# A change to a kernel

A Trainium2 kernel in raw Bass. Each change is traced through the code before it is run; then its result is given, and at the end why.

## The inputs

The reference program's inputs, by name, type and shape:

~~~text
x: float32 [8, 100, 512]
ctx_2048: float32 [8, 361, 512]
mask_BxSxS2_ff0: float32 [8, 100, 361]
L0_xattn_decay: float32 []
L0_xattn_W_in: float32 [512, 512]
L0_xattn_b_in: float32 [512]
L0_xattn_W_out: float32 [512, 512]
L0_xattn_b_out: float32 [512]
L0_xattn_gamma: float32 [512]
L0_xattn_beta: float32 [512]
L0_ffn_w1: float32 [2048, 512]
L0_ffn_w2: float32 [512, 2048]
L0_ffn_gamma: float32 [512]
L1_xattn_wq: float32 [512, 512]
L1_xattn_bq: float32 [512]
L1_xattn_wk: float32 [512, 512]
L1_xattn_bk: float32 [512]
L1_xattn_wv: float32 [512, 512]
L1_xattn_bv: float32 [512]
L1_xattn_wo: float32 [512, 512]
L1_xattn_bo: float32 [512]
L1_ffn_gate_w: float32 [8, 512]
L1_ffn_gate_b: float32 [8]
L1_ffn_bias: float32 [8]
L1_ffn_w1: float32 [8, 352, 512]
L1_ffn_b1: float32 [8, 352]
L1_ffn_w2: float32 [8, 512, 352]
L1_ffn_b2: float32 [8, 512]
~~~

## The kernel

This version passes the check below. Parts that the changes do not touch are left out, as marked.

~~~python
from contextlib import ExitStack
import concourse.bass as bass
from concourse import mybir
ALU = mybir.AluOpType
ACT = mybir.ActivationFunctionType
AX = mybir.AxisListType
F32 = mybir.dt.float32
F32R = mybir.dt.float32r
BF16 = mybir.dt.bfloat16
FP8 = mybir.dt.float8e4
I32 = mybir.dt.int32
B, S, D = 8, 100, 512
T = 361
P = 128
KC = D // P
NT = 3
TC = -(-T // NT)
# ... lines 18 to 24 stand in the diff
WP = D * FF // P // NW
E, EH = 8, 352
EC = 118
# ... lines 28 to 35 left out
def block_kernel(nc, x, ctxT, mask, decay, win, b_in, wout, b_out, gamma0, beta0, w1, w2, gammaf,
                 wq, bq, wk, bk, wv, bv, wo, bo, gate_w, gate_b, gate_bias, ew1, eb1, ew2, out):
    with ExitStack() as whole:
        def sb(stack, name, shape, dt=F32):
            return stack.enter_context(nc.sbuf_tensor(name, shape, dt))
        sems = {}
        def sem(name):
            if name not in sems:
# ... lines 44 to 52 stand in the diff
        slots_in = nc.dram_tensor("slots_in", [NBLK * P, ZW], F32, kind="Internal").ap()
        sums_out = nc.dram_tensor("sums_out", [B * S + P, D], F32, kind="Internal").ap()
        swo_dram = nc.dram_tensor("wo_scales", [D], F32, kind="Internal").ap()
        CT = sb(whole, "CT", [P, B, KC * TP])
        VS = sb(whole, "VS", [P, B * NT * VW])
        XR = sb(whole, "XR", [P, B, D])
        ident = sb(whole, "ident", [P, P])
        identb = sb(whole, "identb", [P, P], BF16)
        ones = sb(whole, "ones", [P, P])
        before = sb(whole, "before", [P, P])
        zeros = sb(whole, "zeros", [P, ZW // 2])
        cols = sb(whole, "cols", [P, 48])
        ps = whole.enter_context(nc.psum_tensor("ps", [P, 8, 512], F32))
        def vs(b):
            return VS[:, bass.ds(b * (NT * VW), NT * VW)]
# ... lines 68 to 93 left out
        cw, krow = h[:, 0:TP], h[:, TP:2 * TP]
        junk = [h[:, (2 + i) * TP:(2 + i) * TP + T] for i in range(3)]
        summ, boutB = xq[0:B, :], y[0:B, :]
        a.close()
        def stage(i):
            at = 2 * NT * VW + (i % NW) * WP
            return VS[:, at:at + WP]
        bb = ExitStack()
        staging = ExitStack()
# ... lines 103 to 116 stand in the diff
        oQT = sb(bb, "oQT", [P, KC, S], BF16)
        g2 = sb(bb, "g2", [P, D])
        xq2b = sb(bb, "xq2b", [P, D], BF16)
        xq2T = oQT
        xbo = sb(bb, "xbo", [P, D])
        y2 = sb(bb, "y2", [P, D])
        sxB = sb(bb, "sxB", [P, S])
        t1 = sb(bb, "qt", [P, KC, S])
        swqB, bqB = sb(bb, "swqB", [P, KC, S]), sb(bb, "bqB", [P, KC, S])
        bvB, boB, swoB = sb(bb, "bvB", [P, D]), sb(bb, "boB", [P, D]), sb(bb, "swoB", [P, D])
        wqT = sb(bb, "wqT", [P, 2, KC, D], BF16)
        wsm = sb(bb, "wsm", [P, 4, 2, KC])
        bqS = sb(bb, "bqS", [P, KC])
        st6b, mvb = sb(bb, "st6b", [P, 6]), sb(bb, "mvb", [P, 2])
        tb = sb(bb, "tb", [P, 24])
        rinv = sb(bb, "rinv", [P, HEADS])
        bb.close()
        cc = ExitStack()
        z, zT = sb(cc, "z", [P, B, ZW]), sb(cc, "zT", [P, 2, KC, S])
        st6c, mvc = sb(cc, "st6c", [P, B, 6]), sb(cc, "mvc", [P, B, 2])
        rsc = sb(cc, "rsc", [P, 2, B])
        gwT, gbB = sb(cc, "gwT", [P, KC, E]), sb(cc, "gbB", [P, 2, E])
        sc, sc2, cand = (sb(cc, n_, [P, B, E]) for n_ in ("sc", "sc2", "cand"))
        hot = sb(cc, "hot", [P, 3, B, E])
        best = sb(cc, "best", [P, 2, B])
        first_ = sb(cc, "first", [P, 2, B])
# ... lines 143 to 158 left out
        def batches(eng, body):
            body(0, 0, 0, True, False)
            with eng.Fori(0, B // 2 - 1) as it:
                body(it * 2 + 1, 1, it, False, False)
                body(it * 2 + 2, 0, it + 1, False, False)
            body(B - 1, 1, B // 2 - 1, False, True)
# ... lines 165 to 175 left out
        def block_expert(engine, s):
            return nc.values_load(blk_x[0:1, bass.ds(s, 1)], engines=[engine], min_val=0, max_val=E - 1,
                                  skip_runtime_bounds_check_because="it is a count held to E - 1 when made")
        def chain(eng, name, per):
            class Chain:
                def turn(self, t):
                    self.base, self.k = t * per, 0
                def __call__(self, ins, by_itself=False):
                    self.k += 1
                    ins.then_inc(sem(name), 1)
                    if by_itself:
                        alone(eng, (name, self.base + self.k))
                    else:
                        eng.wait_ge(sem(name), self.base + self.k)
# ... lines 190 to 208 stand in the diff
            eng.sem_inc(sem("gone_on"), 1)
        block = whole.enter_context(nc.Block())
        @block.sync
        def _(sp):
# ... lines 213 to 215 left out
            sp.dma_start(CT[:, 0, :], ctxT[0]).then_inc(sem("ctx_in0"), 16)
# ... lines 217 to 220 left out
            for b in range(1, B):
                sp.dma_start(CT[:, b, :], ctxT[b]).then_inc(sem(f"ctx_in{b}"), 16)
# ... lines 223 to 229 left out
            for t, src in ((gamma0B, gamma0), (beta0B, beta0), (gammafB, gammaf)):
                sp.dma_start(t[0:S, :], src.partition_broadcast(S)).then_inc(sem("vec_in"), 16)
# ... lines 232 to 235 left out
            for i in range(NBLK // 4):
                sp.dma_start(slots_in[i * 4 * P:(i + 1) * 4 * P].rearrange("(p r) (q c) -> p (r q) c", r=4, q=2),
                             zeros[:].unsqueeze(1).to_broadcast([P, 8, ZW // 2])).then_inc(sem("slots_zero"), 16)
# ... lines 239 to 241 left out
            with sp.Fori(0, B) as b:
                sp.wait_ge(sem("summ_used"), after(b))
                sp.dma_start(summB[0:S], summ_dram[b].partition_broadcast(S)).then_inc(sem("summ_in"), 16)
            sp.wait_ge(sem("a_done"), 4)
            sp.dma_start(wst[:, 0], wq).then_inc(sem("wqo_in"), 16)
            sp.dma_start(wst[:, 1], wo).then_inc(sem("wqo_in"), 16)
            sp.dma_start(bqS[:], bq).then_inc(sem("wqo_in"), 16)
            for t, src in ((bvB, bv), (boB, bo)):
                sp.dma_start(t[0:S, :], src.partition_broadcast(S)).then_inc(sem("bvo_in"), 16)
            sp.wait_ge(sem("wscale"), 1)
            sp.dma_start(swo_dram.rearrange("(j p) -> p j", p=P), wsm[:, 1, 1, :], allow_slow_non_contiguous=True)\
              .then_inc(sem("scratch_out"), 16)
            sp.wait_ge(sem("scratch_out"), 32)
            sp.dma_start(swoB[0:S, :], swo_dram.partition_broadcast(S)).then_inc(sem("bvo_in"), 16)
# ... lines 256 to 290 stand in the diff
            sp.dma_start(gwT[:], gate_w).then_inc(sem("c_in"), 16)
            sp.dma_start(gbB[0:S, 0, :], gate_b.partition_broadcast(S)).then_inc(sem("c_in"), 16)
            sp.dma_start(gbB[0:S, 1, :], gate_bias.partition_broadcast(S)).then_inc(sem("c_in"), 16)
# ... lines 294 to 308 left out
        def _(g):
            n = [0]
            def step(ins):
                n[0] += 1
                ins.then_inc(sem("pool_setup"), 1)
                g.wait_ge(sem("pool_setup"), n[0])
# ... lines 315 to 324 left out
            def rsqrt(dst, src, tmp, eps, tag, count, width=1):
                g.tensor_scalar(tmp, src, eps, None, ALU.add).then_inc(sem(tag + "_t"), 1)
# ... lines 327 to 332 left out
            def norms(b):
                g.wait_ge(sem("x1"), after(b))
                g.tensor_tensor(xb[0:S], XR[0:S, b, :], beta0B[0:S], ALU.add).then_inc(sem("xb"), 1)
                alone(g, ("mvA", b * 2 + 1))
                rsqrt(tk[0:S, 1:2], mv[0:S, 1:2], tk[0:S, 0:1], LN_EPS, "rsA", b * 3 + 1).then_inc(sem("rsA"), 1)
                alone(g, ("mvA", b * 2 + 2))
                rsqrt(tk[0:S, 3:4], mv[0:S, 1:2], tk[0:S, 2:3], LN_EPS, "rsA", b * 3 + 2).then_inc(sem("rsF"), 1)
                alone(g, ("rsF", b + 1))
                g.tensor_scalar(tk[0:S, 4:5], mv[0:S, 1:2], tk[0:S, 3:4], tk[0:S, 3:4], ALU.mult, ALU.mult)\
                 .then_inc(sem("msF"), 1)
                alone(g, ("msF", b + 1))
                rsqrt(tk[0:S, 6:7], tk[0:S, 4:5], tk[0:S, 5:6], RMS_EPS, "rsA", b * 3 + 3).then_inc(sem("rms"), 1)
                alone(g, ("rms", b + 1))
                g.tensor_tensor(tk[0:S, 7:8], tk[0:S, 3:4], tk[0:S, 6:7], ALU.mult).then_inc(sem("uscale"), 1)
            def body(b, last):
                alone(g, ("h_round", b + 1), ("t2", after(b * 2)))
                g.tensor_scalar(hq[0:S, FF // 2:], h[0:S, FF // 2:], -MAGIC, 1.0, ALU.add, ALU.mult)\
# ... lines 350 to 373 stand in the diff
            def with_bo(b):
                g.wait_ge(sem("x3"), after(b))
                g.tensor_tensor(xbo[0:S], XR[0:S, b, :], boB[0:S], ALU.add).then_inc(sem("xbo"), 1)
            def body(b, j, u, first, last):
                if not first:
# ... lines 379 to 386 stand in the diff
            with_bo(B - 1)
            g.wait_ge(sem("xbo"), B)
            g.tensor_copy(cols[:, 20:21], cols[:, 1:2]).then_inc(sem("b_done"), 1)
# ... lines 390 to 411 left out
            for t in range(NBLK):
# ... lines 413 to 416 left out
                g.indirect_dma_start(sums_out, bass.IndirectOffsetOnAxis(backI[:, t:t + 1], 0), yb[:, t % 2, :], None,
                                     bounds_check=B * S + P - 1, compute_op=ALU.add).then_inc(sem(f"y_out{t % 2}"), 16)
        @block.scalar
        def _(act):
# ... lines 421 to 424 left out
            act.copy(wkH[:].rearrange("p k n -> p (k n)"), stage(0)).then_inc(sem("wkvH"), 1)
            act.wait_ge(sem("stage_in1"), 16)
            act.copy(wvH[:].rearrange("p k n -> p (k n)"), stage(1)).then_inc(sem("wkvH"), 1)
            act.wait_ge(sem("consts"), 1)
            def high_context(b):
                act.copy(cxH[:].rearrange("p k t -> p (k t)"), CT[:, b, :]).then_inc(sem("cxH"), 1)
            for w in range(2):
# ... lines 432 to 443 left out
                for c in range(NW):
                    act.activation(stage(2 + c), stage(2 + c), ACT.Identity, bias=cols[:, C_MAGIC:C_MAGIC + 1],
                                   scale=wsc[:, w, 2:3]).then_inc(sem("w_round"), 1)
            def body(b, last):
                for m in range(KC):
                    if m == KC - 1:
                        act.wait_ge(sem("t1"), after(b + 1))
                        act.copy(xqT[:].rearrange("p k s -> p (k s)"), ps[:, 6, 0:KC * S // 2].bitcast(BF16))\
                           .then_inc(sem("xqT"), 1)
                    alone(act, ("k_mm", b * KC + m + 1))
                    act.activation(CT[:, b, m * TP:(m + 1) * TP], ps[:, m % 2, 0:TP], ACT.Identity,
                                   bias=biases[:, 1, m:m + 1]).then_inc(sem("k_copied"), 1)
                act.wait_ge(sem("dq1"), b + 1)
                act.wait_ge(sem("hq0"), after(b))
                act.wait_ge(sem("hq1"), after(b))
                for m in range(4):
                    act.wait_ge(sem("g1"), after(b * 4 + m + 1))
                    act.activation(h[0:S, m * 512:(m + 1) * 512], ps[0:S, 2 + m, :], ACT.Gelu,
                                   scale=tk[0:S, 12:13]).then_inc(sem("gelu"), 1)
                for half in range(2):
                    act.wait_ge(sem("t2"), after(b * 2 + 1 + half))
                    act.copy(hqT[:, half * 8:half * 8 + 8, :].rearrange("p k s -> p (k s)"),
                             ps[:, 6 + half, 0:4 * S].bitcast(BF16)).then_inc(sem("hqT0"), 1)
                if not last:
                    alone(act, ("v_mm", after((b + 1) * NT)))
                    high_context(b + 1)
            passes(act, body)
            act.wait_ge(sem("hqT0"), after(2 * B))
            act.copy(cols[:, 21:22], cols[:, 0:1]).then_inc(sem("a_done"), 1)
            act.wait_ge(sem("a_done"), 4)
            act.wait_ge(sem("wscale"), 2)
            for w in range(2):
                for j in range(KC):
                    act.activation(wst[:, w, j, :], wst[:, w, j, :], ACT.Identity, bias=cols[:, C_MAGIC:C_MAGIC + 1],
                                   scale=wsm[:, 2, w, j:j + 1]).then_inc(sem("wq_round"), 1)
# ... lines 479 to 488 stand in the diff
                   .then_inc(sem("xq2T"), 1)
            def turned_o(b):
# ... lines 491 to 522 stand in the diff
            act.wait_ge(sem("b_done"), 4)
            for b in range(B):
                act.wait_ge(sem("z_t"), b + 1)
                act.copy(zT[:, b % 2].rearrange("p k s -> p (k s)"), ps[:, b % 2, 0:KC * S]).then_inc(sem("zT"), 1)
            act.wait_ge(sem("gap"), 1)
            act.activation(gate[0:S, 1], gate[0:S, 0], ACT.Exp).then_inc(sem("gap_exp"), 1)
            def step(s, j, u):
                if started(s):
                    act.wait_ge(sem("h_turned"), s)
                    act.copy(hTe[0:EC, 1 - j].rearrange("p c s -> p (c s)"), ps[0:EC, 5 - j, 0:3 * P])\
                       .then_inc(sem("hT"), 1)
                if within(s, 0):
                    act.wait_ge(sem("h_biased"), s + 1)
                    act.activation(hs[:, j, 0:EH], hb[:, j], ACT.Silu).then_inc(sem("h_act"), 1)
                if started(s):
                    act.wait_ge(sem("y_mm"), s)
                    if s > 2:
                        act.wait_ge(sem(f"y_out{1 - j}"), 16 * ((s - 1) // 2))
                    act.wait_ge(sem("x_taken"), s)
                    act.activation(yb[:, 1 - j], ps[:, 7 - j, :], ACT.Copy, scale=share[:, s - 1:s])\
                       .then_inc(sem("y_copied"), 1)
            act.wait_ge(sem("c_setup"), 8)
            blocks(step)
        @block.tensor
# ... lines 547 to 552 stand in the diff
                pe.matmul(ps[:, 5, w * NW:(w + 1) * NW], ones[:, :], asum[:, w, :], start=True, stop=True)\
                  .then_inc(sem("pe_once"), 1)
            pe.wait_ge(sem("kvw"), KC * B)
# ... lines 556 to 569 left out
            def keys(b, m):
                if m < 2:
                    pe.wait_ge(sem("v_copied"), after(b * NT))
# ... lines 573 to 581 left out
            def values(b, c):
                if c < 2:
                    pe.wait_ge(sem("k_copied"), after(b * KC + c + 3))
                else:
                    pe.wait_ge(sem("v_copied"), after(b * NT + 1))
                n = 0
                for cx, wt in ((cxH, wvH), (cxH, wvL), (cxL, wvH)):
                    for k in range(KC):
                        mm = pe.matmul(ps[0:TC, c % 2, :], cx[:, k, c * TC:(c + 1) * TC], wt[:, k, :],
                                       start=(n == 0), stop=(n == 3 * KC - 1))
                        n += 1
                mm.then_inc(sem("v_mm"), 1)
            def body(b, last):
# ... lines 595 to 602 left out
                mm.then_inc(sem("t1"), 1)
# ... lines 604 to 614 left out
                pe.wait_ge(sem("x2"), after(b))
                for half in range(2):
# ... lines 617 to 619 left out
                    mm.then_inc(sem("t2"), 1)
# ... lines 621 to 627 left out
            pe.wait_ge(sem("x2"), after(B))
            pe.matmul(ps[:, 0, 0:1], ones[:, :], ones[:, 0:1], start=True, stop=True).then_inc(sem("a_done"), 1)
            pe.wait_ge(sem("a_done"), 4)
            for i in range(8):
                w, k = divmod(i, KC)
# ... lines 633 to 639 left out
            def turn_rows(src, name, b):
                for k in range(KC):
                    mm = pe.transpose(ps[:, 7, k * S // 2:(k + 1) * S // 2].bitcast(BF16), src[0:S, k * P:(k + 1) * P],
                                      identb[0:S, 0:S])
# ... lines 644 to 714 stand in the diff
            pe.wait_ge(sem("x3"), after(B))
            pe.matmul(ps[:, 0, 0:1], ones[:, :], ones[:, 0:1], start=True, stop=True).then_inc(sem("b_done"), 1)
            pe.wait_ge(sem("b_done"), 4)
            pe.wait_ge(sem("experts_in"), 32 * E)
            pe.wait_ge(sem("c_in"), 64)
            for b in range(B + 1):
                if b < B:
                    pe.wait_ge(sem("z"), b + 1)
                    for k in range(KC):
                        mm = pe.transpose(ps[:, b % 2, k * S:(k + 1) * S], z[0:S, b, k * P:(k + 1) * P],
                                          ident[0:S, 0:S])
# ... lines 726 to 746 left out
            def step(s, j, u):
                if within(s, 0):
                    e = block_expert(mybir.EngineType.PE, s)
                    pe.wait_ge(sem("xT"), s + 1)
                    for k in range(KC):
                        mm = pe.matmul(ps[:, 2 + j, 0:EH], xT[:, j, k, :], CT[:, e, k * EH:(k + 1) * EH],
                                       start=(k == 0), stop=(k == KC - 1))
                    mm.then_inc(sem("h_mm"), 1)
                if started(s):
                    pe.wait_ge(sem("h_act"), s)
                    for c in range(3):
                        mm = pe.transpose(ps[0:EC, 5 - j, c * P:(c + 1) * P], hs[:, 1 - j, c * EC:(c + 1) * EC], ident[:, :])
                    mm.then_inc(sem("h_turned"), 1)
                if within(s, 1):
                    turn_x(s + 1, 1 - j, u + j)
                if started(s):
                    e = block_expert(mybir.EngineType.PE, s - 1)
                    pe.wait_ge(sem("hT"), s)
                    for c in range(3):
                        mm = pe.matmul(ps[:, 7 - j, :], hTe[0:EC, 1 - j, c, :], vs(e)[0:EC, c * D:(c + 1) * D],
                                       start=(c == 0), stop=(c == 2))
                    mm.then_inc(sem("y_mm"), 1)
# ... lines 769 to 772 left out
        def _(dve):
# ... lines 774 to 791 left out
            for b in range(B):
                dve.wait_ge(sem(f"ctx_in{b}"), 16)
                for k in range(KC):
# ... lines 795 to 797 left out
                    dve.tensor_tensor_reduce(out=junk[i % 3], in0=CT[:, b, k * TP:k * TP + T], in1=cw[:, 0:T],
                                             scale=1.0, scalar=0.0, op0=ALU.mult, op1=ALU.add,
                                             accum_out=kvw[:, k, b:b + 1]).then_inc(sem("kvw"), 1)
            def w_scale(w):
# ... lines 802 to 804 left out
                dve.reciprocal(wsc[:, w, 2:3], wsc[:, w, 1:2]).then_inc(sem("w_scale"), 1)
            def ternary(w):
                dst = (w1q, w2q)[w]
# ... lines 808 to 813 left out
            dve.tensor_tensor(xm[:], ps[:, 7, 0:KC * B].rearrange("p (k b) -> p k b", k=KC),
                              biases[:, 2, :].unsqueeze(2).to_broadcast([P, KC, B]), ALU.add).then_inc(sem("xm"), 1)
# ... lines 816 to 823 left out
            dve.tensor_tensor(summ, ps[0:B, 6, :], boutB, ALU.add).then_inc(sem("summ_ready"), 1)
# ... lines 825 to 835 left out
            def rows(b):
# ... lines 837 to 839 left out
                dve.scalar_tensor_tensor(out=y[0:S], in0=xr, scalar=rs0[0:S, bass.ds(b, 1)], in1=summB[0:S],
                                         op0=ALU.mult, op1=ALU.add).then_inc(sem("summ_used"), 1)
                dve.wait_ge(sem("summ_used"), after(b + 1))
# ... lines 843 to 849 left out
                dve.scalar_tensor_tensor(out=xr, in0=xq[0:S], scalar=tk[0:S, 1:2], in1=xb[0:S],
                                         op0=ALU.mult, op1=ALU.add).then_inc(sem("x1"), 1)
            def ffn_rows(b):
# ... lines 853 to 867 left out
                dve.wait_ge(sem("t1"), after(b))
                dve.tensor_scalar(xqb[0:S], xq[0:S], MAGIC, None, ALU.subtract).then_inc(sem("xqb"), 1)
                chr_.end()
            def body(b, last):
# ... lines 872 to 883 left out
                ch(dve.reciprocal(tk[0:S, 20:21], tk[0:S, 19:20]))
                ch(dve.tensor_scalar(tk[0:S, 21:22], tk[0:S, 20:21], QMAX, None, ALU.mult))
                dve.tensor_scalar(h[0:S, FF // 2:], h[0:S, FF // 2:], tk[0:S, 21:22], MAGIC, ALU.mult, ALU.add)\
                   .then_inc(sem("h_round"), 1)
                ch(dve.tensor_scalar(h[0:S, 0:FF // 2], h[0:S, 0:FF // 2], tk[0:S, 21:22], MAGIC, ALU.mult, ALU.add))
                dve.wait_ge(sem("t2"), after(b * 2))
                dve.tensor_scalar(hq[0:S, 0:FF // 2], h[0:S, 0:FF // 2], MAGIC, None, ALU.subtract)\
                   .then_inc(sem("hq0"), 1)
                for c in range(NT):
# ... lines 893 to 901 stand in the diff
                if not last:
                    ffn_rows(b + 1)
                dve.wait_ge(sem("g2"), after(b + 1))
                dve.scalar_tensor_tensor(out=xr, in0=ps[0:S, 7, :], scalar=tk[0:S, 22:23], in1=xr,
                                         op0=ALU.mult, op1=ALU.add).then_inc(sem("x2"), 1)
# ... lines 907 to 909 left out
            passes(dve, body)
            dve.wait_ge(sem("x2"), after(B))
            dve.tensor_copy(cols[:, 22:23], cols[:, 0:1]).then_inc(sem("a_done"), 1)
            dve.wait_ge(sem("a_done"), 4)
            ch = once
            dve.wait_ge(sem("wqo_in"), 48)
# ... lines 916 to 922 left out
            dve.reciprocal(wsm[:, 2], wsm[:, 1]).then_inc(sem("wscale"), 1)
            dve.wait_ge(sem("wqo_in"), 48)
            inv = float(HD) ** -0.5
            for m in range(KC):
                dve.tensor_scalar(swqB[:, m, :], ones[:, 0:S], wsm[:, 1, 0, m:m + 1], inv, ALU.mult, ALU.mult)
                ch(dve.tensor_scalar(bqB[:, m, :], ones[:, 0:S], bqS[:, m:m + 1], inv, ALU.mult, ALU.mult))
            for i in range(8):
                dve.wait_ge(sem("wq_round"), i + 1)
                dve.tensor_scalar(wstb[:, i // KC, i % KC, :], wst[:, i // KC, i % KC, :], MAGIC, None, ALU.subtract)\
                   .then_inc(sem("wq_b"), 1)
            for i in range(1, 8, 2):
# ... lines 934 to 1021 stand in the diff
            dve.wait_ge(sem("c_in"), 64)
            dve.wait_ge(sem("c_setup"), 8)
# ... lines 1024 to 1028 left out
            for b in range(B):
                dve.tensor_scalar(z[0:S, b, 0:D], XR[0:S, b, :], mvc[0:S, b, 0:1], rsc[0:S, 1, b:b + 1],
                                  ALU.subtract, ALU.mult).then_inc(sem("z"), 1)
            dve.wait_ge(sem("logit"), B)
            def over_b(v):
                return v.unsqueeze(1).to_broadcast([S, B, E])
# ... lines 1035 to 1050 left out
            dve.tensor_tensor(hot[0:S, 2], hot[0:S, 0], hot[0:S, 1], ALU.add).then_inc(sem("hot"), 1)
            dve.tensor_tensor(gate[0:S, 0], best[0:S, 1], best[0:S, 0], ALU.subtract).then_inc(sem("gap"), 1)
# ... lines 1053 to 1058 left out
            dve.tensor_tensor(z[0:S, :, D:D + E], cand[0:S], pick[0:S], ALU.add).then_inc(sem("shares"), 1)
# ... lines 1060 to 1087 left out
            def step(s, j, u):
                if within(s, 0):
                    e = block_expert(mybir.EngineType.DVE, s)
                    take_x(s, j, e)
                    alone(dve, ("h_mm", s + 1))
                    dve.tensor_tensor(hb[:, j], ps[:, 2 + j, 0:EH], b1B[:, e, :], ALU.add).then_inc(sem("h_biased"), 1)
                if within(s, 1):
                    copy_x(s + 1, 1 - j)
# ... lines 1096 to 1149 left out
~~~

## The check

Each version is built for the chip and then run in the instruction-level simulator with its race detector on. The run must end, and the outputs must be finite and agree with the reference within bounds. A version can fail by a data race, a semaphore race, a deadlock, NaN or inf, wrong values, a read of memory that it has not written, or a refusal by the build. The simulator fills memory that was never written with NaN and refuses most reads of bytes that still belong to an earlier tile.

## Change 1, to the kernel above

~~~diff
--- before.py
+++ after.py
@@ -18,7 +18,7 @@
 TP = 364
 HEADS, HD = 16, 32
 HPC = P // HD
-VW = HEADS * (HD + 1)
+VW = HEADS * HD
 FF = 2048
 FC = FF // P
 NW = 4
@@ -44,9 +44,9 @@
                 sems[name] = whole.enter_context(nc.semaphore(name))
             return sems[name]
         credited = ("g1", "g2", "gelu", "hq0", "hq1", "hqT0", "k_copied", "oQT", "oQb",
-                    "o_norm", "summ_used", "t1", "t2", "v_copied", "v_mm", "x1", "x2", "x3",
-                    *(f"{name}{r}" for name in ("exp", "masked", "p_copied", "p_turned", "pv", "score")
-                      for r in range(2)))
+                    "o_norm", "o_back", "oT_out", "summ_used", "t1", "t2", "v_copied", "v_mm", "x1", "x2", "x3",
+                    *(f"{name}{r}" for name in ("p_copied", "p_turned") for r in range(2)),
+                    *(f"{name}{r}" for name in ("exp", "masked", "score") for r in range(HPC)))
         def after(count):
             return count + 1
         summ_dram = nc.dram_tensor("summary_rows", [B, D], F32, kind="Internal").ap()
@@ -103,14 +103,12 @@
         wst = sb(staging, "wst", [P, 2, KC, D])
         wstb = sb(staging, "wstb", [P, 2, KC, D], BF16)
         staging.close()
-        KH = sb(bb, "KH", [P, KC, TP], F32R)
-        qH, qL = sb(bb, "qH", [P, KC, S], F32R), sb(bb, "qL", [P, KC, S], F32R)
-        K3 = sb(bb, "K3", [3 * HD, HEADS, TP], F32R)
-        q3 = sb(bb, "q3", [3 * HD, HEADS, S], F32R)
+        qn = sb(bb, "qn", [P, 2, KC, S])
         maskS = sb(bb, "maskS", [P, 2, T + 1])
-        sN = sb(bb, "sN", [P, 2, TP])
-        pE = sb(bb, "pE", [P, 2, NT * TC + 1])
-        pT = sb(bb, "pT", [P, 2, NT, S])
+        sN = sb(bb, "sN", [P, HPC, TP])
+        pE = sb(bb, "pE", [P, HPC, NT * TC + 1])
+        pT = sb(bb, "pT", [P, 2 * KC, NT, S])
+        sums, oTs = sb(bb, "sums", [P, 2, HEADS]), sb(bb, "oTs", [P, KC, S])
         nmx = sb(bb, "nmx", [P, HEADS])
         oN = sb(bb, "oN", [P, D])
         oQb = sb(bb, "oQb", [P, D], BF16)
@@ -190,19 +188,16 @@
                 def end(self):
                     assert self.k == per, (name, self.k)
             return Chain()
-        def head(i):
-            return i % KC, i // KC, i % KC * HPC + i // KC
-        TURN, MIX = 2, 3
+        TURN = 2
+        def groups_mixed(groups):
+            return groups + 2
         def behind(b, i, first):
             if i >= 0:
                 return b, i
             return None if first else (b - 1, i + HEADS)
-        def turn_done(eng, name, b, r):
-            for q in range(2):
-                eng.wait_ge(sem(f"{name}{q}"), after(b * 8 + 2 * r + 2))
-        def stacked(eng, b):
+        def read_by_heads(eng, b):
             for r in range(HPC):
-                eng.wait_ge(sem(f"kq_in{r}"), (b + 1) * 96)
+                eng.wait_ge(sem(f"score{r}"), after((b + 1) * KC))
         def alone(eng, *waits):
             for name, v in waits:
                 eng.wait_ge(sem(name), v)
@@ -256,35 +251,16 @@
             for j in range(2):
                 sp.dma_start(maskS[0:S, j, 0:T], mask[j]).then_inc(sem(f"mask_in{j}"), 16)
             def expert_loads(b, j, more):
-                stacked(sp, b)
+                read_by_heads(sp, b)
                 sp.dma_start(CT[:, b, 0:KC * EH], ew1[b]).then_inc(sem("experts_in"), 16)
-                sp.wait_ge(sem("o_norm"), after(b + 1))
+                sp.wait_ge(sem("mixed"), groups_mixed((b + 1) * KC))
                 sp.dma_start(vs(b)[0:EC, 0:3 * D], ew2[b]).then_inc(sem("experts_in"), 16)
                 if more:
                     sp.wait_ge(sem("mask_used"), b + 1)
                     sp.dma_start(maskS[0:S, j, 0:T], mask[b + 2]).then_inc(sem(f"mask_in{j}"), 16)
-            def stack(dst, parts, r):
-                for i, src in enumerate(parts):
-                    sp.dma_start(dst[i * HD:(i + 1) * HD, r::HPC, :].bitcast(F32), src[r * HD:(r + 1) * HD].bitcast(F32))\
-                      .then_inc(sem(f"kq_in{r}"), 16)
-            def stack_batch(b, first):
-                low = CT[:, b, :].bitcast(F32R).rearrange("p (k t) -> p k t", k=KC)
-                sp.wait_ge(sem("kL"), b + 1)
-                for r in range(HPC):
-                    if r == HPC - 1:
-                        sp.wait_ge(sem("q_ready"), b + 1)
-                        for q in range(HPC - 1):
-                            stack(q3, (qH, qL, qH), q)
-                    if not first:
-                        turn_done(sp, "score", b - 1, r)
-                    stack(K3, (KH, KH, low), r)
-                stack(q3, (qH, qL, qH), HPC - 1)
-            stack_batch(0, True)
-            stack_batch(1, False)
             with sp.Fori(0, B // 2 - 1) as it:
                 for j in range(2):
                     expert_loads(it * 2 + j, j, True)
-                    stack_batch(it * 2 + j + 2, False)
             expert_loads(B - 2, 0, False)
             expert_loads(B - 1, 1, False)
             sp.wait_ge(sem("b_done"), 4)
@@ -350,24 +326,14 @@
                  .then_inc(sem("hq1"), 1)
                 if not last:
                     norms(b + 1)
-                g.wait_ge(sem("v_copied"), after((b + 1) * NT))
-                g.tensor_copy(vs(b)[0:TC, :].rearrange("p (c h w) -> p c h w", c=NT, h=HEADS)[:, :, :, HD],
-                              ones[0:TC, 0:NT * HEADS].rearrange("p (c h) -> p c h", c=NT))\
-                 .then_inc(sem("v_ones"), 1)
             g.wait_ge(sem("vec_in"), 64)
             norms(0)
             passes(g, body)
             g.wait_ge(sem("hq1"), after(B))
-            g.wait_ge(sem("v_ones"), B)
             g.tensor_copy(cols[:, 20:21], cols[:, 0:1]).then_inc(sem("a_done"), 1)
             g.wait_ge(sem("a_done"), 4)
-            for i in range(2):
+            for i in range(HPC):
                 g.memset(pE[0:S, i, T:NT * TC + 1], 0.0).then_inc(sem("pool_setup"), 1)
-            def low_keys(b):
-                g.wait_ge(sem("kH"), b + 1)
-                g.tensor_tensor(CT[:, b, :].bitcast(F32R), CT[:, b, :],
-                                KH[:].rearrange("p k t -> p (k t)").bitcast(F32), ALU.subtract)\
-                 .then_inc(sem("kL"), 1)
             def rstd_b(b):
                 alone(g, ("mvB", b + 1))
                 rsqrt(tb[0:S, 1:2], mvb[0:S, 1:2], tb[0:S, 0:1], LN_EPS, "rsB_t", b + 1).then_inc(sem("rsB"), 1)
@@ -379,8 +345,6 @@
                     with_bo(b - 1)
                 if not last:
                     rstd_b(b + 1)
-                    low_keys(b + 1)
-            low_keys(0)
             rstd_b(0)
             g.wait_ge(sem("bvo_in"), 48)
             batches(g, body)
@@ -479,10 +443,6 @@
             for i in range(0, 8, 2):
                 act.wait_ge(sem("wq_t"), i + 1)
                 act.copy(wqT[:, i // KC, i % KC, :], ps[:, i, 0:D // 2].bitcast(BF16)).then_inc(sem("wqT_act"), 1)
-            def high_keys(b, first):
-                if not first:
-                    stacked(act, b - 1)
-                act.copy(KH[:].rearrange("p k t -> p (k t)"), CT[:, b, :]).then_inc(sem("kH"), 1)
             def turned_x(b):
                 act.wait_ge(sem("xq2_t"), b + 1)
                 act.copy(xq2T[:].rearrange("p k s -> p (k s)"), ps[:, 7, 0:KC * S // 2].bitcast(BF16))\
@@ -491,32 +451,39 @@
                 act.wait_ge(sem("oq_t"), b + 1)
                 act.copy(oQT[:].rearrange("p k s -> p (k s)"), ps[:, 7, 0:KC * S // 2].bitcast(BF16))\
                    .then_inc(sem("oQT"), 1)
+            def copy_turned(bt, ht):
+                r, n = ht % 2, bt * 8 + ht // 2
+                act.wait_ge(sem(f"p_turned{r}"), after(n + 1))
+                act.wait_ge(sem("mixed"), groups_mixed(bt * KC + ht // HPC - 1))
+                act.copy(pT[0:TC, ht % (2 * HPC)].rearrange("p c s -> p (c s)"), ps[0:TC, 4 + r, 0:NT * S])\
+                   .then_inc(sem(f"p_copied{r}"), 1)
             def body(b, j, u, first, last):
-                for h_ in range(HEADS + (TURN if last else 0)):
-                    if h_ < HEADS:
-                        r, n = h_ % 2, b * 8 + h_ // 2
-                        act.wait_ge(sem(f"masked{r}"), after(n + 1))
-                        act.wait_ge(sem(f"p_turned{r}"), after(n))
-                        act.activation(pE[0:S, r, 0:T], sN[0:S, r, 0:T], ACT.Exp, scale=-1.0,
-                                       bias=nmx[0:S, h_:h_ + 1]).then_inc(sem(f"exp{r}"), 1)
+                for h_ in range(HEADS):
+                    g, q = h_ // HPC, h_ % HPC
+                    act.wait_ge(sem(f"masked{q}"), after(b * KC + g + 1))
+                    if not (first and g == 0):
+                        act.wait_ge(sem(f"p_turned{h_ % 2}"), after(b * 8 + h_ // 2 - 1))
+                    act.activation(pE[0:S, q, 0:T], sN[0:S, q, 0:T], ACT.Exp, scale=-1.0, bias=nmx[0:S, h_:h_ + 1],
+                                   accum_out=sums[0:S, j, h_:h_ + 1]).then_inc(sem(f"exp{q}"), 1)
                     at_turn = behind(b, h_ - TURN, first)
                     if at_turn:
-                        bt, ht = at_turn
-                        r, n = ht % 2, bt * 8 + ht // 2
-                        act.wait_ge(sem(f"p_turned{r}"), after(n + 1))
-                        act.wait_ge(sem(f"pv{r}"), after(n))
-                        act.copy(pT[0:TC, r].rearrange("p c s -> p (c s)"), ps[0:TC, 2 + r, 0:NT * S])\
-                           .then_inc(sem(f"p_copied{r}"), 1)
-                    if h_ == 5 and not last:
-                        high_keys(b + 1, False)
-                    if h_ == 6 and not last:
+                        copy_turned(*at_turn)
+                    if h_ == 1 and not last:
                         turned_x(b + 1)
-                    if h_ == 10 and not first:
+                    if h_ == 3 and not first:
+                        rows_out(b - 1)
+                    if h_ == 11 and not first:
                         turned_o(b - 1)
+            def rows_out(b):
+                act.wait_ge(sem("mixed"), groups_mixed((b + 1) * KC))
+                act.wait_ge(sem("o_back"), after(b))
+                act.copy(oTs[:].rearrange("p k s -> p (k s)"), ps[:, 6, 0:KC * S]).then_inc(sem("oT_out"), 1)
             act.wait_ge(sem("wq_t"), 8)
-            high_keys(0, True)
             turned_x(0)
             batches(act, body)
+            for ht in range(HEADS - TURN, HEADS):
+                copy_turned(B - 1, ht)
+            rows_out(B - 1)
             turned_o(B - 1)
             act.wait_ge(sem("oQT"), after(B))
             act.copy(cols[:, 21:22], cols[:, 1:2]).then_inc(sem("b_done"), 1)
@@ -547,6 +514,7 @@
         def _(pe):
             for name in credited:
                 pe.sem_inc(sem(name), 1)
+            pe.sem_inc(sem("mixed"), 2)
             pe.wait_ge(sem("consts"), 1)
             def weight_total(w):
                 pe.wait_ge(sem("abs_sum"), NW * (w + 1))
@@ -644,71 +612,85 @@
                 mm.then_inc(sem(name), 1)
             def queries(b):
                 pe.wait_ge(sem("xq2T"), b + 1)
-                pe.transpose(ps[:, 6, KC * S:(KC + 1) * S], tb[0:S, 4:5].to_broadcast([S, P]), ident[0:S, 0:S])
+                pe.transpose(ps[:, 7, KC * S:(KC + 1) * S], tb[0:S, 4:5].to_broadcast([S, P]), ident[0:S, 0:S])
                 for m in range(KC):
                     for k in range(KC):
-                        mm = pe.matmul(ps[:, 6, m * S:(m + 1) * S], wqT[:, 0, k, m * P:(m + 1) * P], xq2T[:, k, :],
+                        mm = pe.matmul(ps[:, 7, m * S:(m + 1) * S], wqT[:, 0, k, m * P:(m + 1) * P], xq2T[:, k, :],
                                        start=(k == 0), stop=(k == KC - 1))
                 mm.then_inc(sem("q_mm"), 1)
             def out_rows(b):
                 pe.wait_ge(sem("oQT"), after(b + 1))
                 for k in range(KC):
-                    mm = pe.matmul(ps[0:S, 6, :], oQT[:, k, :], wqT[:, 1, k, :], start=(k == 0), stop=(k == KC - 1))
+                    mm = pe.matmul(ps[0:S, 7, :], oQT[:, k, :], wqT[:, 1, k, :], start=(k == 0), stop=(k == KC - 1))
                 mm.then_inc(sem("wo_mm"), 1)
-            def body(b, j, u, first, last):
-                for h_ in range(HEADS + (MIX if last else 0)):
-                    if h_ < HEADS:
-                        r, n, hd = h_ % 2, b * 8 + h_ // 2, head(h_)[2]
-                        if h_ % KC == 0:
-                            pe.wait_ge(sem(f"kq_in{h_ // KC}"), (b + 1) * 96)
-                        pe.wait_ge(sem(f"masked{r}"), after(n))
-                        pe.matmul(ps[0:S, r, 0:TP], q3[:, hd, :], K3[:, hd, :], start=True, stop=True)\
-                          .then_inc(sem(f"score{r}"), 1)
-                    at_turn = behind(b, h_ - TURN, first)
-                    if at_turn and at_turn[1] < HEADS:
-                        bt, ht = at_turn
-                        r, n = ht % 2, bt * 8 + ht // 2
-                        pe.wait_ge(sem(f"exp{r}"), after(n + 1))
-                        pe.wait_ge(sem(f"p_copied{r}"), after(n))
-                        for c in range(NT):
-                            mm = pe.transpose(ps[0:TC, 2 + r, c * S:(c + 1) * S], pE[0:S, r, c * TC:(c + 1) * TC],
-                                              ident[0:S, 0:S])
-                        mm.then_inc(sem(f"p_turned{r}"), 1)
-                    at_mix = behind(b, h_ - MIX, first)
-                    if at_mix:
-                        bm, hh = at_mix
-                        r, n, hd = hh % 2, bm * 8 + hh // 2, head(hh)[2]
-                        pe.wait_ge(sem(f"p_copied{r}"), after(n + 1))
-                        if hh == 0:
-                            pe.wait_ge(sem("o_norm"), after(bm))
-                        for c in range(NT):
-                            at = c * VW + hd * (HD + 1)
-                            mm = pe.matmul(ps[0:S, 4 + hd // 8, hd % 8 * (HD + 1):(hd % 8 + 1) * (HD + 1)],
-                                           pT[0:TC, r, c, :], vs(bm)[0:TC, at:at + HD + 1],
-                                           start=(c == 0), stop=(c == NT - 1))
-                        mm.then_inc(sem(f"pv{r}"), 1)
-                    if h_ == 5 and not last:
+            def scores(b, g):
+                if g == 0:
+                    pe.wait_ge(sem("q_ready"), b + 1)
+                for r in range(HPC):
+                    pe.wait_ge(sem(f"masked{r}"), after(b * KC + g))
+                for r in range(HPC):
+                    at = slice(r * HD, (r + 1) * HD)
+                    pe.matmul(ps[0:S, r, 0:T], qn[at, b % 2, g, :], CT[at, b, g * TP:g * TP + T], start=True, stop=True)\
+                      .then_inc(sem(f"score{r}"), 1)
+            def turn_head(b, h_):
+                r, n = h_ % 2, b * 8 + h_ // 2
+                pe.wait_ge(sem(f"exp{h_ % HPC}"), after(b * KC + h_ // HPC + 1))
+                pe.wait_ge(sem(f"p_copied{r}"), after(n))
+                for c in range(NT):
+                    mm = pe.transpose(ps[0:TC, 4 + r, c * S:(c + 1) * S], pE[0:S, h_ % HPC, c * TC:(c + 1) * TC],
+                                      ident[0:S, 0:S])
+                mm.then_inc(sem(f"p_turned{r}"), 1)
+            def mix_group(b, g):
+                for r in range(2):
+                    pe.wait_ge(sem(f"p_copied{r}"), after(b * 8 + 2 * g + 2))
+                if g == 0:
+                    pe.wait_ge(sem("oT_out"), after(b))
+                for c in range(NT):
+                    for r in range(HPC):
+                        at = c * VW + (g * HPC + r) * HD
+                        mm = pe.matmul(ps[r * HD:(r + 1) * HD, 6, g * S:(g + 1) * S], vs(b)[0:TC, at:at + HD],
+                                       pT[0:TC, (g * HPC + r) % (2 * HPC), c, :], start=(c == 0), stop=(c == NT - 1))
+                mm.then_inc(sem("mixed"), 1)
+            def rows_back(b):
+                pe.wait_ge(sem("oT_out"), after(b + 1))
+                if b < B - 2:
+                    pe.wait_ge(sem("q_ready"), b + 3)
+                pe.wait_ge(sem("x3"), after(b))
+                for k in range(KC):
+                    mm = pe.transpose(ps[0:S, 7, k * P:(k + 1) * P], oTs[:, k, :], ident[:, :])
+                mm.then_inc(sem("o_back"), 1)
+            def body(b):
+                for h_ in range(HEADS):
+                    g = h_ // HPC
+                    if h_ % HPC == 0:
+                        if g < KC - 1:
+                            scores(b, g + 1)
+                        elif b < B - 1:
+                            scores(b + 1, 0)
+                    turn_head(b, h_)
+                    if h_ % HPC == 1 and b * KC + g:
+                        mix_group(*divmod(b * KC + g - 1, KC))
+                    if h_ == 0 and b < B - 1:
                         pe.wait_ge(sem("xq2b"), b + 2)
-                        if not first:
-                            pe.wait_ge(sem("oQT"), after(b - 1))
+                        pe.wait_ge(sem("x3"), after(b - 1))
                         turn_rows(xq2b, "xq2_t", b + 1)
-                    if h_ == 7 and not last:
-                        if not first:
-                            pe.wait_ge(sem("x3"), after(b - 1))
+                    if h_ == 2 and b < B - 1:
                         queries(b + 1)
-                    if h_ == 9 and not first:
-                        if not last:
-                            pe.wait_ge(sem("xq2T"), b + 2)
+                    if h_ == 4 and b:
+                        rows_back(b - 1)
+                    if h_ == 9 and b:
                         pe.wait_ge(sem("oQb"), after(b))
                         turn_rows(oQb, "oq_t", b - 1)
-                    if h_ == 11 and not first:
-                        if not last:
-                            pe.wait_ge(sem("q_ready"), b + 2)
+                    if h_ == 11 and b:
                         out_rows(b - 1)
             pe.wait_ge(sem("xq2b"), 1)
             turn_rows(xq2b, "xq2_t", 0)
             queries(0)
-            batches(pe, body)
+            scores(0, 0)
+            for b in range(B):
+                body(b)
+            mix_group(B - 1, KC - 1)
+            rows_back(B - 1)
             pe.wait_ge(sem("oQb"), after(B))
             turn_rows(oQb, "oq_t", B - 1)
             out_rows(B - 1)
@@ -893,9 +875,7 @@
                     if c == NT - 1 and not last:
                         rows(b + 1)
                     dve.wait_ge(sem("v_mm"), after(b * NT + c + 1))
-                    dve.tensor_copy(vs(b)[0:TC, c * VW:(c + 1) * VW].rearrange("p (h w) -> p h w", h=HEADS)[:, :, 0:HD],
-                                    ps[0:TC, c % 2, :].rearrange("p (h w) -> p h w", h=HEADS))\
-                       .then_inc(sem("v_copied"), 1)
+                    dve.tensor_copy(vs(b)[0:TC, c * VW:(c + 1) * VW], ps[0:TC, c % 2, :]).then_inc(sem("v_copied"), 1)
                 if not last:
                     low_context(b + 1)
                 ch(dve.tensor_scalar(tk[0:S, 22:23], tk[0:S, 19:20], wsc[0:S, 1, 1:2], 1.0 / QMAX, ALU.mult, ALU.mult))
@@ -934,88 +914,74 @@
                 dve.wait_ge(sem("wq_t"), i + 1)
                 dve.tensor_copy(wqT[:, i // KC, i % KC, :], ps[:, i, 0:D // 2].bitcast(BF16)).then_inc(sem("wqT_dve"), 1)
             dve.wait_ge(sem("bvo_in"), 48)
-            chp, chf = chain(dve, "dve_prep", 11), chain(dve, "dve_finish", 7)
+            chp, chf = chain(dve, "dve_prep", 9), chain(dve, "dve_finish", 7)
             def row_scale(ch, rows, am, scale, inv_):
                 ch(dve.tensor_reduce(am, rows, AX.X, ALU.max, apply_absolute_value=True))
                 ch(dve.tensor_scalar(scale, am, 1.0 / QMAX, 1e-8, ALU.mult, ALU.max))
                 ch(dve.reciprocal(inv_, scale))
-            def prep_stats(b):
+            def prep_stats(b, j):
                 chp.turn(b)
                 chp(dve.bn_stats(st6b[0:S], XR[0:S, b, :]), True)
                 dve.bn_aggr(mvb[0:S], st6b[0:S]).then_inc(sem("mvB"), 1)
-            def prep_norm(b):
+            def prep_norm(b, j):
                 dve.wait_ge(sem("rsB"), b + 1)
                 chp(dve.tensor_scalar(g2[0:S], XR[0:S, b, :], mvb[0:S, 0:1], tb[0:S, 1:2], ALU.subtract, ALU.mult))
-            def prep_scale(b):
+            def prep_scale(b, j):
                 row_scale(chp, g2[0:S], tb[0:S, 3:4], tb[0:S, 4:5], tb[0:S, 5:6])
-            def prep_round(b):
+            def prep_round(b, j):
                 chp(dve.tensor_scalar(g2[0:S], g2[0:S], tb[0:S, 5:6], MAGIC, ALU.mult, ALU.add))
                 dve.tensor_scalar(xq2b[0:S], g2[0:S], MAGIC, None, ALU.subtract).then_inc(sem("xq2b"), 1)
-            def prep_rescale(b):
+            def prep_rescale(b, j):
                 dve.wait_ge(sem("q_mm"), b + 1)
-                chp(dve.tensor_copy(sxB[:], ps[:, 6, KC * S:(KC + 1) * S]))
-                chp(dve.tensor_tensor(t1[:], ps[:, 6, 0:KC * S].rearrange("p (k s) -> p k s", k=KC),
+                chp(dve.tensor_copy(sxB[:], ps[:, 7, KC * S:(KC + 1) * S]))
+                chp(dve.tensor_tensor(t1[:], ps[:, 7, 0:KC * S].rearrange("p (k s) -> p k s", k=KC),
                                       sxB[:].unsqueeze(1).to_broadcast([P, KC, S]), ALU.mult))
-            def prep_bias(b):
+            def prep_bias(b, j):
                 chp(dve.tensor_tensor(t1[:], t1[:], swqB[:], ALU.mult))
-                chp(dve.tensor_tensor(t1[:], t1[:], bqB[:], ALU.add))
-            def prep_split(b, first):
-                if not first:
-                    stacked(dve, b - 1)
-                chp(dve.tensor_copy(qH[:], t1[:]))
-                dve.tensor_tensor(qL[:], t1[:], qH[:].bitcast(F32), ALU.subtract).then_inc(sem("q_ready"), 1)
+                dve.tensor_tensor(qn[:, j], t1[:], bqB[:], ALU.add).then_inc(sem("q_ready"), 1)
                 chp.end()
-            def finish1(b):
+            def finish1(b, j):
                 chf.turn(b)
-                for r in range(2):
-                    dve.wait_ge(sem(f"pv{r}"), after((b + 1) * 8))
-                o = ps[0:S, 4:6, 0:8 * (HD + 1)].rearrange("p g (h w) -> p g h w", h=8)
-                chf(dve.reciprocal(rinv[0:S].rearrange("p (g h) -> p g h", g=2), o[:, :, :, HD]))
-                dve.tensor_tensor(oN[0:S].rearrange("p (g h w) -> p g h w", g=2, h=8), o[:, :, :, 0:HD],
-                                  rinv[0:S].rearrange("p (g h) -> p g h", g=2).unsqueeze(3)
-                                  .to_broadcast([S, 2, 8, HD]), ALU.mult).then_inc(sem("o_norm"), 1)
-            def finish2(b):
+                dve.wait_ge(sem("o_back"), after(b + 1))
+                chf(dve.reciprocal(rinv[0:S], sums[0:S, j]))
+                dve.tensor_tensor(oN[0:S].rearrange("p (h w) -> p h w", h=HEADS),
+                                  ps[0:S, 7, :].rearrange("p (h w) -> p h w", h=HEADS),
+                                  rinv[0:S].unsqueeze(2).to_broadcast([S, HEADS, HD]), ALU.mult).then_inc(sem("o_norm"), 1)
+            def finish2(b, j):
                 dve.wait_ge(sem("o_norm"), after(b + 1))
                 chf(dve.tensor_tensor(oN[0:S], oN[0:S], bvB[0:S], ALU.add))
-            def finish3(b):
+            def finish3(b, j):
                 row_scale(chf, oN[0:S], tb[0:S, 6:7], tb[0:S, 7:8], tb[0:S, 8:9])
-            def finish4(b):
+            def finish4(b, j):
                 chf(dve.tensor_scalar(oN[0:S], oN[0:S], tb[0:S, 8:9], MAGIC, ALU.mult, ALU.add))
                 dve.tensor_scalar(oQb[0:S], oN[0:S], MAGIC, None, ALU.subtract).then_inc(sem("oQb"), 1)
-            def finish5(b):
+            def finish5(b, j):
                 dve.wait_ge(sem("wo_mm"), b + 1)
-                chf(dve.scalar_tensor_tensor(out=y2[0:S], in0=ps[0:S, 6, :], scalar=tb[0:S, 7:8], in1=swoB[0:S],
+                chf(dve.scalar_tensor_tensor(out=y2[0:S], in0=ps[0:S, 7, :], scalar=tb[0:S, 7:8], in1=swoB[0:S],
                                              op0=ALU.mult, op1=ALU.mult))
                 chf.end()
                 dve.wait_ge(sem("xbo"), b + 1)
                 dve.tensor_tensor(XR[0:S, b, :], y2[0:S], xbo[0:S], ALU.add).then_inc(sem("x3"), 1)
             def body(b, j, u, first, last):
                 dve.wait_ge(sem(f"mask_in{j}"), 16 * u + 16)
-                for h_ in range(HEADS + 1):
-                    if h_ < HEADS:
-                        r, n = h_ % 2, b * 8 + h_ // 2
-                        alone(dve, (f"score{r}", after(n + 1)), (f"exp{r}", after(n)))
-                        dve.tensor_tensor_reduce(out=sN[0:S, r, 0:T], in0=ps[0:S, r, 0:T], in1=maskS[0:S, j, 0:T],
-                                                 scale=-1.0, scalar=3.4e38, op0=ALU.add, op1=ALU.min,
-                                                 accum_out=nmx[0:S, h_:h_ + 1]).then_inc(sem(f"masked{r}"), 1)
+                for h_ in range(HEADS):
+                    q, n = h_ % HPC, b * KC + h_ // HPC
+                    alone(dve, (f"score{q}", after(n + 1)), (f"exp{q}", after(n)))
+                    dve.tensor_tensor_reduce(out=sN[0:S, q, 0:T], in0=ps[0:S, q, 0:T], in1=maskS[0:S, j, 0:T],
+                                             scale=-1.0, scalar=3.4e38, op0=ALU.add, op1=ALU.min,
+                                             accum_out=nmx[0:S, h_:h_ + 1]).then_inc(sem(f"masked{q}"), 1)
                     if not first and h_ in finish_at:
-                        finish_at[h_](b - 1)
+                        finish_at[h_](b - 1, 1 - j)
                     if not last and h_ in prep_at:
-                        prep_at[h_](b + 1)
+                        prep_at[h_](b + 1, 1 - j)
                 dve.tensor_copy(cols[:, 24:25], cols[:, 0:1]).then_inc(sem("mask_used"), 1)
-            finish_at = {2: finish1, 5: finish2, 6: finish3, 7: finish4, 13: finish5}
-            prep_at = {0: prep_stats, 2: prep_norm, 3: prep_scale, 4: prep_round,
-                       8: prep_rescale, 9: prep_bias, 10: lambda b: prep_split(b, False)}
-            prep_stats(0)
-            prep_norm(0)
-            prep_scale(0)
-            prep_round(0)
-            prep_rescale(0)
-            prep_bias(0)
-            prep_split(0, True)
+            finish_at = {9: finish1, 10: finish2, 11: finish3, 12: finish4, 15: finish5}
+            prep_at = {0: prep_stats, 1: prep_norm, 2: prep_scale, 3: prep_round, 6: prep_rescale, 7: prep_bias}
+            for step in prep_at.values():
+                step(0, 0)
             batches(dve, body)
             for step in finish_at.values():
-                step(B - 1)
+                step(B - 1, (B - 1) % 2)
             dve.wait_ge(sem("x3"), after(B))
             dve.tensor_copy(cols[:, 22:23], cols[:, 1:2]).then_inc(sem("b_done"), 1)
             dve.wait_ge(sem("b_done"), 4)
~~~

### Trace

1. Hunks in order.
   - `VW` goes from 528 to 512, which changes the size of `VS` and `vs(b)` and the offset of `stage`.
   - The credited names gain `o_back`, `oT_out` and four-way `exp`/`masked`/`score`, and lose `pv`.
   - After `staging.close()`, `KH`, `qH`, `qL`, `K3` and `q3` go. `qn`, wider `sN`/`pE`/`pT`, `sums` and `oTs` come.
   - Helpers: `groups_mixed` and `read_by_heads` replace `head`, `stacked` and `turn_done`.
   - SP: the stacking DMAs go, and expert loads wait on `score{r}` and `mixed`.
   - Pool: `v_ones` and `low_keys` go, and four `pE` memsets replace two.
   - ACT: `accum_out` sums, `copy_turned` and `rows_out`.
   - PE: scores in banks 0-3, turns in 4-5, mix in 6, everything else in 7, and `mixed` gets a credit of 2.
   - DVE: plain V copy, `chp` of 9, `finish1` reads bank 7, and new `finish_at`/`prep_at` tables.

2. `VW`. `NT * VW` = 1536, and the expert load `vs(b)[0:EC, 0:3 * D]` needs exactly 1536. `stage` ends at 3072 + 4*2048 = 11264, below 8*1536 = 12288. The V copy moves 512 columns from `ps[0:TC, c % 2, :]`, also 512. This closes.

3. Chains. For `chp`: stats 1, norm 1, `row_scale` 3, round 1, rescale 2, bias 1, which is 9. For `chf`: 1 + 1 + 3 + 1 + 1 = 7. Both match their `per`.

4. Scores. Head g*4+r reads partitions 32r..32r+31 of `qn` and of `CT` chunk g. Each of the four row tiles writes its own bank r, so different row tiles never share a bank, which is what the Trainium skill's PSUM page warns about. Start partitions 0/32/64/96 agree with its TensorE page. Rewriting bank r waits for `masked{r}` at `after(b * KC + g)`, the previous group's read. `qn[1-j]` is rewritten at h_ 7 of batch b, after DVE waited on every score of batch b-1. This closes.

5. Mix in bank 6. Four interleaved accumulations write quadrants r = 0..3. Does `start` of one clear another? The zero region is the bank times the written quadrants, so they are independent. Groups in other columns of the same quadrant are already finished, and only bits are cleared. The next batch waits for `oT_out`. This closes.

6. `pT` slots `ht % 8` hold two groups. Writing group G needs G-1 groups mixed, and the wait is `groups_mixed(G - 1)`: 1 for G = 0, met by the credit of 2, and 3 for G = 2, met by the first mix. `pE[q]` is reused after head h_-4 was turned: for b=0, h_=4 the wait is `after(1)`, which is head 0. This closes.

7. Deadlock, middle batch b.
   - PE h0 issues scores(b,1) after DVE h0-3, then waits for `xq2b` from DVE h3. Those masks need the previous group's exps, and scores that PE already issued in batch b-1.
   - ACT h1 `turned_x` needs PE h0. PE h2 queries feed DVE h6.
   - PE h1 mixes (b-1,3), ACT h3 `rows_out` follows, and PE h4 `rows_back` needs `q_ready` from DVE h7, whose scores are already out.
   - DVE h9 `finish1` needs PE h4. PE h9 needs `oQb` from DVE h12, whose score came at PE h8 and whose exp at ACT h8.
   - PE h11 needs ACT h11, which needs PE h9. DVE h15 needs PE h11.

   No cycle is found.

8. Bank 7. The order is turn, `xq2T` read, queries, `q_ready`, `rows_back`, `oQb`, turn, `oQT`, `out_rows`, `x3`. Every step has its wait. This closes.

9. Where do the new buffers lie? `staging` holds `wst` of 2*4*512*4 = 16384 bytes and `wstb` of 8192, bytes 0..24575 relative to the start of `bb`. `staging.close()` frees them, so the following tensors take the same bytes.
   - Old layout: `KH` 5824, `qH`/`qL` 3200, `K3` 23296, `q3` 6400, so `maskS` began at 38720 and `pE` lay beyond it, clear of staging.
   - New layout: `qn` 0..3199, `maskS` (2*362*4 = 2896) 3200..6095, `sN` (4*364*4 = 5824) 6112..11935, `pE` (5824) 11936..17759, `pT` from 17760.

   So `maskS`, `sN` and most of all `pE` now lie over `wst` and `wstb`.

10. Who uses those bytes, and when? SP: `sp.wait_ge(sem("a_done"), 4)` then `sp.dma_start(wst[:, 0], wq)` and `sp.dma_start(wst[:, 1], wo)`. Pool: `g.wait_ge(sem("a_done"), 4)` then directly `for i in range(HPC): g.memset(pE[0:S, i, T:NT * TC + 1], 0.0)`. Slot 0's three columns start at 11936 + 361*4 = 13380, which is inside `wst[:, 1]` (8192..16383), row 2, column 273. Slots 1 and 2, at 14836 and 16292, are also in `wst`. Slot 3, at 17748, is in `wstb`.

11. Is there an order between memset and DMA? Both wait only for `a_done` at 4, and neither waits for the other. `wqo_in` is awaited by DVE, not by Pool before the memset. ACT later rewrites `wst` in place (`wq_round`) and DVE writes `wstb` (`wq_b`), also without waiting on these memsets. Nothing orders these two writes. If the memset lands first, the wo DMA also destroys the zeros of the `pE` pads.

12. The mask DMA `maskS[0:S, j, 0:T]` falls at 3200..6095, inside `wst[:, 0]`. Before it, SP waits only for `wscale` and `scratch_out`; the `wscale` increment by DVE's `reciprocal` precedes ACT's rounding of `wst`. The shown lines have no wait for `wq_round` or `wq_b`, so ACT's read and write of `wst[:, 0]` rows 1 and 2 can meet the DMA. This is a second race of the same kind. `sN` and `qn` are written later: `sN` follows scores and `q_ready`, and `qn` follows `q_mm`, so they are safe.

13. Weighing. Semaphore counts, slots and bank use hold. The fault is the layout: removing the large `KH`..`q3` block slid `maskS` and `pE` under the staging tensors, while their first writers still wait only as if their bytes were free. The `pE` memset against the `wo` load comes first, right after `a_done`, and is unordered on every schedule; the mask load follows. Corrupted weights would be the consequence, but the race detector should report the unordered accesses first. The forecast is a data race in SBUF.

Verdict before the run: it fails with a data race (chance of passing: 4 in 100).

### Result

The version failed with a data race.

~~~text
RaceCondition: Single-core race (core 0)
WRITE(wst) without proper synchronization with prior op WRITE(pE) which is Pool instruction #98, but this WRITE is only synchronized with Pool instructions through #97. The current op is SDMA packets on HWDGE queue of SP (qSPDynamicHW) engines 0,1,2,3,4,5,6,7,8,9,10,11,12,13,14,15 (#43 on engine 0).
Prior Instruction I-400 :  PL Memset wait:S[a_done]>=4 out=[dt.float32@pE_set+361:[[1456, 100], [1, 3]]] mode=Const constant=0  update:S[pool_setup]++1
Current Instruction I-112 :  SP DMACopy out=[dt.float32@wst_set+2048:[[4096, 128], [1, 2048]]] in=[dt.float32@in_wo_set:[[2048, 128], [1, 2048]]] queue=qSPDynamicHW mode=Copy oob_is_err=True cce_op=AluOpType.bypass single_packet=False ant_dge_precooked=True  update:S[wqo_in]+=16
~~~

## Trying a fix

Steps 9 to 11 found this fault. Pool instruction #98 is the memset of `pE` at +361; SP's copy at `wst_set+2048` is the `wo` load. Both wait only for `a_done`. Step 12's mask load needs the same cure: `maskS` must leave staging too.

~~~diff
--- before.py
+++ after.py
@@ -105,7 +105,5 @@
         staging.close()
         qn = sb(bb, "qn", [P, 2, KC, S])
-        maskS = sb(bb, "maskS", [P, 2, T + 1])
         sN = sb(bb, "sN", [P, HPC, TP])
-        pE = sb(bb, "pE", [P, HPC, NT * TC + 1])
         pT = sb(bb, "pT", [P, 2 * KC, NT, S])
         sums, oTs = sb(bb, "sums", [P, 2, HEADS]), sb(bb, "oTs", [P, KC, S])
@@ -119,4 +117,6 @@
         xbo = sb(bb, "xbo", [P, D])
         y2 = sb(bb, "y2", [P, D])
+        maskS = sb(bb, "maskS", [P, 2, T + 1])
+        pE = sb(bb, "pE", [P, HPC, NT * TC + 1])
         sxB = sb(bb, "sxB", [P, S])
         t1 = sb(bb, "qt", [P, KC, S])
~~~

Up to `y2` the sizes now add to 31456 bytes, so `maskS` and `pE` lie above staging's 24576. The tensors that slide under it, `oN`, `oQb`, `oQT` and part of `g2`, are first written by DVE or ACT after `wq_t` reached 8; `sums`, `nmx` and `oTs` follow the scores. The total of `bb` is unchanged. The remaining risk is a fault that the early stop hid in the new attention schedule. Chance of passing: 85 in 100.

The patched version passed the check.

The pass confirms that the reported pair came from the overlap, and the patch cures it: `maskS` and `pE` no longer share staging's bytes. It was not run on a chip. Nothing of the change is given up. Moving `maskS` was not tested alone, and that its load raced rests on left-out lines. "Both wait only for `a_done`" is false: SP first waits for `summ_used` and Pool for `hq1`, though neither orders the pair.

## Why change 1 failed

The rule, from the message: a write by Pool and a write by a DMA to the same bytes need proper synchronization. Before the change, 38720 bytes of late-written tensors stood ahead of `maskS`, `sN` and `pE`, so their first writers needed no wait for staging.

A chip could be harmed (not run): nothing in the code orders the DMA and Pool. Zeros can replace `wo` elements, up to nine on each of 100 partitions.

The trace in hindsight. The forecast was right. Steps 9 to 11 decided it.

Step 12 is false in "SP waits only for `wscale` and `scratch_out`": SP also waits for `summ_used` and `a_done` at 4. Step 11's "Both wait only for `a_done`" likewise omits Pool's earlier `hq1` wait and SP's `summ_used`. None of these orders the pairs.

Step 12 also rests on left-out lines for the other increment that SP's `scratch_out` wait at 32 counts. Which increment meets SP's `wscale` wait at 1 does not matter, since ACT's rounding waits for 2. Its mask-load race was never reported, since the check stopped earlier; the patched version no longer has that overlap. That pass also settles, for the simulator, the doubts on deadlock and bank reuse in steps 4 to 8.

To carry over. When a change removes, shrinks or reorders tensors allocated over a closed staging stack, add up the offsets of those that follow. For each one that now overlaps a staging tensor, check that its first write is ordered after that tensor's last use.
